# A change to a kernel

A Trainium2 kernel in raw Bass. Each change is traced through the code before it is run; then its result is given, and at the end why.

## The inputs

The reference program's inputs, by name, type and shape:

~~~text
x: float32 [16, 128, 1024]
ctx_4096: float32 [16, 128, 1024]
g_xattn: float32 [1]
g_ffn: float32 [1]
L0_xattn_weight: float32 [128, 128, 3]
L0_ffn_gate_w: float32 [1024, 8]
L0_ffn_up_w: float32 [1024, 2048]
L0_ffn_down_w: float32 [2048, 1024]
L0_ffn_fc1_w: float32 [1024, 512]
L0_ffn_fc2_w: float32 [512, 1024]
L0_ffn_expert_w: float32 [512, 512]
L0_ffn_ln_gamma: float32 [1024]
L0_ffn_ln_beta: float32 [1024]
~~~

## The kernel

This version passes the check below. Parts that the changes do not touch are left out, as marked.

~~~python
from contextlib import ExitStack
import concourse.bass as bass
from concourse import mybir
ALU = mybir.AluOpType
ACT = mybir.ActivationFunctionType
AX = mybir.AxisListType
F32 = mybir.dt.float32
F16 = mybir.dt.float16
BF16 = mybir.dt.bfloat16
I32 = mybir.dt.int32
P = 128
LN_EPS = 1e-5
# ... lines 13 to 17 left out
WX, WG, WF1, WUP, W2E, WDN = range(6)
LO, HI = 0, 1
GROUP = 42
ORDER = [*(c for i in range(42) for c in (i, 43 + i, 86 + i)), 42, 85]
def flamingo_block(nc, x, ctx, g_xattn, g_ffn, w_xattn, w_gate, w_up, w_down, w_fc1, w_fc2,
                   w_expert, ln_gamma, ln_beta, out):
    B, C, T = x.shape
    IT = w_up.shape[1]
    LT = w_fc1.shape[1]
    NE = w_gate.shape[2]
    KB = T // P
    LAT = LT * P
    BB = 4
    NB = B // BB
    TOK = BB * C
    UT = LT + IT
    HALF = T // 2
    PAIR = TOK // 2
    G = 3
    NR = 4
    NSLOT = NR + G
    NT = T // P
    CTX = (NT + 1) * P
# ... lines 41 to 46 stand in the diff
        def ps(name, shape):
            return es.enter_context(nc.psum_tensor(name, shape, F32))
        def sem(name):
            return es.enter_context(nc.semaphore(name))
        pair_dram = nc.dram_tensor("pair_scratch", (UT, P, 2 * KB * P), F16, kind="Internal").ap()
        sim_dram = nc.dram_tensor("sim_scratch", (G, D), F32, kind="Internal").ap()
        big = sb("big", [P, IT * T], F32)
        def up_raw(it):
            return big[:, it * T:(it + 1) * T].rearrange("p (k i) -> p k i", k=KB)
        dn = big[:, :].bitcast(F16).rearrange("p (c s h) -> p c s h", c=IT, s=2)
        fc1_at = (IT - 2 * LT) * T
        fc1_flat = big[:, fc1_at:fc1_at + LT * T]
        fc1_raw = fc1_flat.rearrange("p (t k i) -> p t k i", t=LT, k=KB)
        fc2_raw = big[:, fc1_at + LT * T:].rearrange("p (m h) -> p m h", m=LT)
        w2_raw = sb("w2", [P, LT, T], F32)
        w2 = w2_raw[:, :, :].bitcast(F16).rearrange("p l (s h) -> p l s h", s=2)
        prod_first = [w2_raw[:, 2, :], w2_raw[:, 3, :]]
        gate = sb("gate", [P, KB, 2 * NE], F16)
        wx = sb("wx", [P, G, 2, P], F16)
        xT_f = sb("xT", [P, KB * TOK], F32)
        xT = xT_f[:, :].bitcast(F16).rearrange("p (k s t) -> p k s t", k=KB, s=2)
        hid = sb("hid", [P, IT * TOK], F32)
        hT = hid[:, :].bitcast(F16).rearrange("p (i s t) -> p i s t", i=IT, s=2)
# ... lines 70 to 73 left out
        wx_raw = hid[:, at + T:at + T + G * P]
        gate_raw = hid[:, at + T + G * P:at + T + G * P + KB * NE].rearrange("p (k e) -> p k e", k=KB)
# ... lines 76 to 89 left out
        u_buf = sb("u_buf", [P, G, T], F32)
# ... lines 91 to 97 left out
        U = [u_buf[:, :, :].bitcast(F16).rearrange("p g (s t) -> p g s t", s=2),
             lgb[:, 0:G * T].bitcast(F16).rearrange("p (g s t) -> p g s t", g=G, s=2)]
        U_first = [u_buf[:, :, :], lgb[:, 0:G * T].rearrange("p (g t) -> p g t", g=G)]
        S_first = [[sides_a[:, :], y[:, :], side_a[:, :]], [hid[:, (2 + k) * T:(3 + k) * T] for k in range(G)],
                   [big[:, (5 + k) * T:(6 + k) * T] for k in range(G)]]
# ... lines 103 to 116 left out
        nmx = sb("nmx", [P, IT], F32)
        fro = sb("fro", [P, LT + IT], F32)
# ... lines 119 to 139 left out
        psP = ps("psP", [P, G, HALF])
        psM = ps("psM", [P, 512])
        up_bank = [psS[:, 0:512], psS[:, 512:1024], psR[:, 0:512], psR[:, 512:1024]]
        turn_bank = [psP[:, 2, :], psM[:, :]]
        norm_at = {WX: psP[:, 2, 8:10], WF1: psM[:, 500:501], WUP: psM[:, 0:IT], W2E: psM[:, 501:502],
                   WDN: psP[:, 2, 1:2]}
        def slot(t):
            s = t % NSLOT
            return ring[:, s] if s < NR else slot_u[:, s - NR]
        const_rdy = sem("const_rdy")
        small_in, g_in, gb_in = sem("small_in"), sem("g_in"), sem("gb_in")
        e_in, f2_in, f1_in = sem("e_in"), sem("f2_in"), sem("f1_in")
        upraw_in = [sem(f"upraw_in{k}") for k in range(IT // 2)]
        dnraw_in = [sem(f"dnraw_in{k}") for k in range(IT)]
        dnsq_in = [sem(f"dnsq_in{k}") for k in range(IT - 2)]
# ... lines 155 to 157 left out
        ctx_first_in = [sem(f"ctx_first_in{k}") for k in range(BB)]
        sim_in = [sem(f"sim_in{k}") for k in range(2)]
        sim_first = [sem(f"sim_first{k}") for k in range(BB)]
        simrow_out, edge_out = sem("simrow_out"), sem("edge_out")
        ring_in = [sem(f"ring_in{k}") for k in range(NR)]
        slot_out = [sem(f"slot_out{k}") for k in range(NSLOT)]
        out_done = sem("out_done")
        tanh_rdy = sem("tanh_rdy")
        amax_rdy, amax_all, scale_rdy = sem("amax_rdy"), sem("amax_all"), sem("scale_rdy")
        wx_hi, wx_rdy, gate_hi, gate_w_rdy = sem("wx_hi"), sem("wx_rdy"), sem("gate_hi"), sem("gate_w_rdy")
        w2_done, w2_out, w2_rdy, w2_sq = sem("w2_done"), sem("w2_out"), sem("w2_rdy"), sem("w2_sq")
        w2_hi, w2_lo = sem("w2_hi"), sem("w2_lo")
        fc1_hi, fc1_rdy = sem("fc1_hi"), sem("fc1_rdy")
        stg_hi, stg_rdy = sem("stg_hi"), sem("stg_rdy")
        dn_sq, dn_hi = sem("dn_sq"), sem("dn_hi")
        dn_rdy = sem("dn_rdy")
        prod1, prod0, prod_used = sem("prod1"), sem("prod0"), sem("prod_used")
        s0_rdy, nrm_rdy, simo_rdy = sem("s0_rdy"), sem("nrm_rdy"), sem("simo_rdy")
        var_rdy = [sem(f"var_rdy{k}") for k in range(3)]
# ... lines 177 to 182 stand in the diff
        xp_hi, xp_rdy, turn_begun, turned = sem("xp_hi"), sem("xp_rdy"), sem("turn_begun"), sem("turned")
        home_rdy = sem("home_rdy")
        up_done, up_evac = sem("up_done"), sem("up_evac")
        relu_rdy, sq_hid, h_hi, h_rdy = sem("relu_rdy"), sem("sq_hid"), sem("h_hi"), sem("h_rdy")
        l_hi = sem("l_hi")
        gate_done, rw_rdy = sem("gate_done"), sem("rw_rdy")
        s_done, r_done, s_evac, r_evac = sem("s_done"), sem("r_done"), sem("s_evac"), sem("r_evac")
        y_nrm, y_fin = sem("y_nrm"), sem("y_fin")
        r_half, nrm_half, fin_half = sem("r_half"), sem("nrm_half"), sem("fin_half")
        EARLY = NSLOT - NR
        W2_SPLIT = {8: (0, 1), 9: (1, 2), 12: (2, 3), 13: (3, 4)}
        DN_SQUARE = {1: (0,), 2: (1,), 3: (2,), 4: (3, 14), 5: (4, 15), 6: (5, 6), 7: (7, 8), 8: (9,), 9: (10,),
                     10: (11,), 11: (12, 13)}
        SQUARED = [c for t in sorted(DN_SQUARE) for c in DN_SQUARE[t]]
        DN_ROW = [2, 3, 4, 5, 6, 7, 2, 3, 4, 5, 6, 7, 4, 5]
        SUM_T, SCALE_T = 11, 13
        DN_SPLIT = {13: (0, 2), 14: (2, 4), 15: (4, 6), 16: (6, 8), 17: (8, 10), 18: (10, 12), 19: (12, 13)}
        DN_LATE = range(13, IT)
        SIM_T = (3, 6, 9, 12)
        SIM_FIRST = (4, 7, 9, 12)
        CTX_FIRST = {4: 1, 7: 2, 9: 3}
        COS_T = 13
        X_T = 8
        XATTN_AT, XATTN_FIRST = (5, 0, 0, 0), (12, 12, 10, 6)
        def out_of(t):
# ... lines 208 to 214 stand in the diff
        def s_of(m, j):
            return S_first[j % 3] if isinstance(m, int) and m == 0 else S_block[min(j, 1)]
        def s_sem(m, j):
            return sim_first[j] if isinstance(m, int) and m == 0 else sim_in[min(j, 1)]
        def b_of(m, j):
            return j % 2 if isinstance(m, int) and m == 0 else 0
        def dn_first(c):
            return hid[:, DN_ROW[c] * T:(DN_ROW[c] + 1) * T] if c < IT - 2 else dn_raw(c)
        def dn_raw(c):
            if c < IT - 2:
                return big[:, (c + 2) * T:(c + 3) * T]
            return lgb[:, LT * TOK + (c - IT + 2) * T:LT * TOK + (c - IT + 3) * T]
        block = es.enter_context(nc.Block())
        @block.sync
        def _(sp):
            def ahead(value):
                return value if isinstance(value, int) else sp.snap(sp.to_reg(value))
            def load_x(m, j):
                sp.dma_start(x_buf[j], x[bass.ds(BB * m + j, 1)].rearrange("o p t -> p (o t)"))\
                    .then_inc(x_in[j % (BB - 1)], 16)
            def store_out(n, j):
                sp.wait_ge(y_fin, ahead(BB * n + j + 1))
                sp.dma_start(out[bass.ds(BB * n + j, 1)].rearrange("o p t -> p (o t)"), y[:, :])\
                    .then_inc(out_done, 16)
            def load_ctx(m, j):
                q = BB * m + j
                if j > 0:
                    sp.wait_ge(prod_used, ahead(2 * q))
                sp.dma_start(scr_a[:, :], ctx[bass.ds(q, 1)].rearrange("o p t -> p (o t)"))\
                    .then_inc(ctx_in, 16)
            def store_sims(m):
                sp.wait_ge(simo_rdy, ahead(m + 1))
                for g, k in ((0, 0), (1, 1), (2, 0)):
# ... lines 248 to 253 stand in the diff
                    sp.dma_start(s_of(m, j)[k][0:G * GROUP, :],
                                 rows.rearrange("(a g) t -> a g t", a=1).broadcast_to([GROUP, G, T]))\
                        .then_inc(s_sem(m, j), 16)
                    sp.dma_start(s_of(m, j)[k][G * GROUP:, :], rows[ends, :]).then_inc(s_sem(m, j), 16)
            def sims_used(m, j):
                q = BB * m + j
                by_vector, by_pool = ahead(2 * (q - BB) + 2), ahead(q - BB + 1)
                sp.wait_ge(f_lo_v, by_vector)
                sp.wait_ge(f_lo_p, by_pool)
            def turn(m, j):
                sp.wait_ge(xp_rdy, ahead(BB * (m - 1) + j + 1))
                sp.sem_inc(turn_begun, 1)
                sp.dma_start_transpose(xT[:, :, :, P * j:P * j + P].rearrange("p k s t -> p (k s) t"),
                                       x_pair.rearrange("p k s i -> p (k s i)")).then_inc(turned, 16)
            def load_tile(t):
                sp.dma_start(ring_f[:, t % NR, :].bitcast(F16), pair_dram[t]).then_inc(ring_in[t % NR], 16)
            def store_tile(t):
                sp.dma_start(pair_dram[t], slot(t).rearrange("p s k i -> p (s k i)"))\
# ... lines 272 to 279 left out
            def first_up_half():
                sp.wait_ge(p_done, 2 * BB)
                for c in (IT - 2, IT - 1):
# ... lines 283 to 288 left out
                for it in range(IT):
                    sp.wait_ge(stg_rdy, it + 1)
                    store_tile(LT + it)
                    if 5 <= it < 13:
                        load_dn_first(it + 1)
                    if it >= 2:
                        load_dn(it - 2)
                    if it == 2:
                        load_ctx(1, 0)
                        sp.wait_ge(w2_done, LT)
# ... lines 299 to 303 left out
            def first_sims(m):
# ... lines 305 to 309 left out
                load_sims(m, 0)
# ... lines 311 to 330 left out
            def down_half(n, phase_a, first=False):
                m = n + 1
                for j in range(BB):
# ... lines 334 to 338 left out
                    if j == 0:
                        tiles, rows = ahead(UT * m), ahead(IT * m)
                        sp.wait_ge(up_done, tiles)
                        sp.wait_ge(h_rdy, rows)
# ... lines 343 to 346 left out
                        load_sims(m, 1)
                    else:
                        if j < BB - 1:
                            sims_used(m, j)
                            load_sims(m, j + 1)
                        store_out(n, j - 1)
                    if first and j == 0:
                        sp.wait_ge(dn_rdy, IT)
                        sp.dma_start(gam, ln_gamma.rearrange("(a h) -> a h", a=1).broadcast_to([P, T]))\
                            .then_inc(gb_in, 16)
                        sp.dma_start(bet, ln_beta.rearrange("(a h) -> a h", a=1).broadcast_to([P, T]))\
# ... lines 358 to 365 left out
                            load_tile(t)
                        sp.wait_ge(home_rdy, ahead(q - BB))
                        load_tile(0)
                    turn(m, j)
            def load_up(k):
                sp.dma_start(big[:, 2 * k * T:(2 * k + 2) * T], w_up[:, 2 * k:2 * k + 2].rearrange("p a t -> p (a t)"))\
                    .then_inc(upraw_in[k], 16)
            for j in range(BB):
                sp.dma_start(ctx_first[j], ctx[j]).then_inc(ctx_first_in[j], 16)
            sp.dma_start(ET, w_expert).then_inc(e_in, 16)
            sp.dma_start(fc2_raw, w_fc2.rearrange("(m p) h -> p m h", p=P)).then_inc(f2_in, 16)
            for j in range(BB):
                sp.dma_start(home[:, j, :], x[j]).then_inc(x_first_in[j], 16)
            sp.dma_start(wx_raw, w_xattn).then_inc(small_in, 16)
            sp.dma_start(gate_raw, w_gate).then_inc(small_in, 16)
            sp.wait_ge(const_rdy, 1)
            sp.dma_start(sim_dram[0, 0:1].rearrange("(a t) -> a t", a=1), zeros[0:1, 0:1]).then_inc(edge_out, 16)
            store_sims(0)
# ... lines 384 to 401 stand in the diff
                load_up(k)
            for t in range(LT):
                store_tile(t)
            first_up_half()
            down_half(0, True, first=True)
            with sp.Fori(1, NB - 1) as n:
                up_half(n, True)
                down_half(n, True)
            up_half(NB - 1, False)
            down_half(NB - 1, False)
            sp.wait_ge(out_done, 16 * (B + 1))
        @block.gpsimd
        def _(pool):
            def products(m, j):
                q = BB * m + j
                pool.wait_ge(ctx_in, 16 * (q - BB + 1))
                pool.wait_ge(prod_used, 2 * q - 1)
                pool.tensor_tensor(sides_a[:, :], scr_a[:, 0:T], scr_a[:, P:CTX], ALU.mult)
                pool.drain().then_inc(prod1, 1)
                pool.tensor_tensor(scr_a[:, :], scr_a[:, :], scr_a[:, :], ALU.mult).then_inc(prod0, 1)
            def weigh(m, j):
                first = isinstance(m, int) and m == 0
                q = BB * m + j
                pool.wait_ge(f_rdy, q + 1)
                pool.wait_ge(s_sem(m, j), sims_loads(m, j))
# ... lines 427 to 433 stand in the diff
                for k in T_ORDER:
                    rows = s_of(m, j)[k]
                    pool.tensor_tensor(rows, f_b[b_of(m, j)][:, k:k + T], rows, ALU.mult).then_inc(t_rdy, 1)
            def f_lo(m, j):
                q, b, k = BB * m + j, b_of(m, j), T_ORDER[0]
                pool.wait_ge(f_hi, G * (q - BB) + 1)
                pool.tensor_tensor(U[b][:, k, 1, :], s_of(m, j)[k], U[b][:, k, 0, :], ALU.subtract)\
                    .then_inc(f_lo_p, 1)
            def finish(n, j):
                pool.wait_ge(y_nrm, BB * n + j + 1)
                pool.tensor_tensor(y[:, :], y[:, :], gam, ALU.mult)
                pool.drain()
                pool.tensor_tensor(y[:, :], y[:, :], home[:, j, :], ALU.add)
                pool.drain().then_inc(y_fin, 1)
            def keep(m, j):
                pool.wait_ge(xn_rdy, BB * m + j + 1)
                pool.tensor_tensor(home[:, j, :], x_buf[j], bet, ALU.add).then_inc(home_rdy, 1)
            def move_w2(l0, l1):
# ... lines 452 to 518 left out
        def _(act):
# ... lines 520 to 525 left out
            def f_rows(m, j):
                first = isinstance(m, int) and m == 0
                q, f = BB * m + j, f_b[b_of(m, j)][:, 1:T + 1]
                act.wait_ge(rs_rdy[LX], q + 1)
                if first:
                    act.wait_ge(const_rdy, 1)
                    if j >= 2:
                        act.wait_ge(t_rdy, G * (j - 1))
                        act.wait_ge(t_first, j - 1)
                    act.activation(f, home[:, j, :], ACT.Identity, bias=rs_x[:, 1, j:j + 1],
                                   scale=rs_x[:, 0, j:j + 1]).then_inc(f_rdy, 1)
                else:
                    act.wait_ge(t_rdy, G * q)
                    act.activation(f, x_buf[j], ACT.Identity, bias=rs[:, LX, 1:2],
                                   scale=rs[:, LX, 0:1]).then_inc(f_rdy, 1)
            def f_his(m, j):
                q, b = BB * m + j, b_of(m, j)
                act.wait_ge(p_done, 2 * q)
                for n, k in enumerate(T_ORDER):
                    act.wait_ge(t_rdy, G * q + n + 1)
                    act.activation(U[b][:, k, 0, :], s_of(m, j)[k], ACT.Copy).then_inc(f_hi, 1)
# ... lines 547 to 557 left out
            def first_xt_hi(j, h):
                act.wait_ge(tr_done, 2 * j + h + 1)
                act.activation(xT[:, 4 * h:4 * h + 4, 0, P * j:P * j + P],
                               turn_bank[h].rearrange("p (k t) -> p k t", k=4), ACT.Copy).then_inc(xt_hi, 1)
# ... lines 562 to 572 left out
            def up_half(n, phase_a, first=False):
                m = n + 1
                for t in range(UT):
# ... lines 576 to 580 left out
                    else:
                        i = IT * n + t - LT
# ... lines 583 to 586 left out
                    if first and EARLY + t < IT:
# ... lines 588 to 595 left out
                    if phase_a and t == X_T:
                        std(LX, BB * m)
                        f_rows(m, 0)
                    if phase_a and t == COS_T:
                        norms(m)
                    if first:
                        for l in range(*W2_SPLIT.get(t, (0, 0))):
                            w2_split_hi(l)
                        for c in DN_SQUARE.get(t, ()):
                            act.wait_ge(dnsq_in[c] if c < IT - 2 else dnraw_in[c], 16)
# ... lines 606 to 629 left out
            def tile_hi(it):
                act.activation(slot(LT + it)[:, 0], up_raw(it), ACT.Copy, scale=wsc[:, WUP:WUP + 1])\
                    .then_inc(stg_hi, 1)
            def down_half(n, phase_a, first=False):
                m = n + 1
                for j in range(BB):
# ... lines 636 to 638 left out
                    if phase_a:
                        if j < BB - 1:
                            std(LX, BB * m + j + 1)
                            f_rows(m, j + 1)
# ... lines 643 to 664 left out
            def up_square(it):
                act.wait_ge(upraw_in[it // 2], 16)
                act.drain()
                act.activation(squares, up_raw(it), ACT.Square, accum_out=nmx[:, it:it + 1])
            def w2_evac(l):
                act.wait_ge(w2_done, l + 1)
                if l == 2:
                    act.wait_ge(prod_used, 2 * BB)
                act.activation(w2_raw[:, l, :], (psS if l % 2 == 0 else psR)[:, :], ACT.Copy)\
                    .then_inc(w2_out, 1)
            def w2_squares(l):
                act.drain()
                act.activation(squares.rearrange("p k i -> p (k i)"), w2_raw[:, l, :], ACT.Square,
                               accum_out=fro[:, l:l + 1])
                act.drain().then_inc(w2_sq, 1)
            def ctx_squares(j):
                act.wait_ge(prod1, j + 1)
                act.activation(ctx_first[j], ctx_first[j], ACT.Square).then_inc(prod0, 1)
            act.dma_start(g_col[:, 0:1], g_xattn.rearrange("(a b) -> a b", a=1).broadcast_to([P, 1]))\
                .then_inc(g_in, 16)
            act.dma_start(g_col[:, 1:2], g_ffn.rearrange("(a b) -> a b", a=1).broadcast_to([P, 1]))\
                .then_inc(g_in, 16)
            act.wait_ge(g_in, 32)
            act.activation(th[:, :], g_col[:, :], ACT.Tanh).then_inc(tanh_rdy, 1)
# ... lines 689 to 695 stand in the diff
            f_rows(0, 0)
            f_rows(0, 1)
            w2_evac(1)
            act.wait_ge(scale_rdy, 1)
# ... lines 700 to 742 stand in the diff
            act.wait_ge(scale_rdy, 3)
            for it in range(EARLY):
                tile_hi(it)
            up_half(0, True, first=True)
            down_half(0, True, first=True)
            with act.Fori(1, NB - 1) as n:
                up_half(n, True)
                down_half(n, True)
            up_half(NB - 1, False)
            down_half(NB - 1, False)
        @block.vector
        def _(dve):
            def half_stats(k, src, h):
                dve.bn_stats(st[:, k, h, :], src[:, HALF * h:HALF * h + HALF])
            def stats(k, src, mvk, sdk, halves=(0, 1)):
                for h in halves:
                    half_stats(k, src, h)
                dve.drain()
# ... lines 761 to 778 left out
            def sums(m, j):
# ... lines 780 to 786 left out
                rows = ctx_first[j] if first else scr_a[:, :]
                dve.tensor_reduce(s0[:, j, :], rows.rearrange("p (i c) -> p i c", c=P), AX.X, ALU.add)\
# ... lines 789 to 805 left out
                dve.drain()
                for k in range(2):
                    dve.reciprocal(nt[:, k, :, 0:NT], nt[:, k, :, 0:NT])
                dve.drain()
                if not (isinstance(m, int) and m == 0):
                    dve.wait_ge(simrow_out, 48 * m)
                dve.tensor_tensor(simo[:, 0], s1[:, :, :], nt[:, 0, :, 0:NT], ALU.mult)
                dve.tensor_tensor(simo[:, 1], s0[:, :, 0:NT], nt[:, 1, :, 0:NT], ALU.mult)
                dve.drain().then_inc(simo_rdy, 1)
            def fc1_los(t0, t1):
                for t in range(t0, t1):
                    dve.wait_ge(fc1_hi, t + 1)
                    dve.scalar_tensor_tensor(out=slot(t)[:, 1], in0=fc1_raw[:, t], scalar=wsc[:, WF1:WF1 + 1],
                                             in1=slot(t)[:, 0], op0=ALU.mult, op1=ALU.subtract)\
                        .then_inc(fc1_rdy, 1)
            def f_los(m, j):
                q, b = BB * m + j, b_of(m, j)
                for n, k in enumerate(T_ORDER[1:]):
# ... lines 824 to 835 stand in the diff
                first = isinstance(m, int) and m == 0
                q = BB * m + j
                xr = home[:, j, :] if first else x_buf[j]
                for h in range(2):
                    xh = xr[:, HALF * h:HALF * h + HALF]
                    dve.wait_ge(p_done, 2 * q + h + 1)
                    dve.scalar_tensor_tensor(out=xh, in0=psP[:, h, :], scalar=c_first if first else c_x, in1=xh,
                                             op0=ALU.mult, op1=ALU.add).then_inc(comb, 1)
                dve.drain()
                normalise(L1, q, xr, 2.0 ** LOG_ACT)
            def x_stats(m, j):
                dve.wait_ge(x_in[j % (BB - 1)], x_loads(m, j))
                normalise(LX, BB * m + j, x_buf[j], 2.0 ** LOG_ACT)
            def x_stats_first():
                for j in range(BB):
                    dve.wait_ge(x_first_in[j], 16)
                    for h in range(2):
                        dve.bn_stats(st_x[:, j, h, :], home[:, j, HALF * h:HALF * h + HALF])
# ... lines 854 to 926 left out
            def tile_lo(it):
                dve.wait_ge(stg_hi, it + 1)
                dve.scalar_tensor_tensor(out=slot(LT + it)[:, 1], in0=up_raw(it), scalar=wsc[:, WUP:WUP + 1],
                                         in1=slot(LT + it)[:, 0], op0=ALU.mult, op1=ALU.subtract)\
# ... lines 931 to 939 left out
            def down_scale():
                norm_scale(WDN, 5)
                dve.tensor_scalar(coef[:, 4:5], wp[:, WUP:WUP + 1], wp[:, WUP:WUP + 1],
# ... lines 943 to 946 left out
            def up_half(n, phase_a, first=False):
                m = n + 1
                for t in range(UT):
# ... lines 950 to 955 left out
                    else:
                        i = IT * n + t - LT
# ... lines 958 to 965 left out
                    if first and EARLY + t < IT:
# ... lines 967 to 980 left out
                    if first and t == SUM_T:
                        dve.wait_ge(dn_sq, IT)
                        norm_sum(WDN, LT, LT + IT)
# ... lines 984 to 989 left out
            def down_half(n, phase_a, first=False):
                m = n + 1
                for j in range(BB):
# ... lines 993 to 995 left out
                    if phase_a:
                        if j < BB - 1:
                            x_stats(m, j + 1)
                        combine(m, j)
# ... lines 1000 to 1007 left out
            def last_rows():
# ... lines 1009 to 1018 left out
                for h in range(2):
                    cols = slice(HALF * h, HALF * h + HALF)
# ... lines 1021 to 1028 left out
            x_stats_first()
            dve.wait_ge(small_in, 32)
            dve.tensor_reduce(amx[:, WX:WX + 1], wx_raw, AX.X, ALU.max, apply_absolute_value=True)
            dve.tensor_reduce(amx[:, WG:WG + 1], gate_raw, AX.XY, ALU.max, apply_absolute_value=True)
            dve.drain().then_inc(amax_rdy, 1)
            dve.wait_ge(amax_all, 1)
            dve.tensor_copy(amr[:, WX:WG + 1], norm_at[WX])
            dve.drain()
            pow2(WX, WG + 1, amr[:, WX:WG + 1], 2.0 ** -23, 0.0)
            dve.drain().then_inc(scale_rdy, 1)
            dve.wait_ge(tanh_rdy, 1)
            dve.tensor_scalar(c_x, wp[:, WX:WX + 1], th[:, 0:1], 2.0 ** -(LOG_ACT + LOG_W), ALU.mult, ALU.mult)
            dve.tensor_scalar(c_first, th[:, 0:1], 2.0 ** -LOG_ACT, None, ALU.mult)
            dve.drain()
            dve.wait_ge(wx_hi, 1)
            dve.scalar_tensor_tensor(out=wx[:, :, 1, :], in0=wx_raw.rearrange("p (g o) -> p g o", g=G),
                                     scalar=wsc[:, WX:WX + 1], in1=wx[:, :, 0, :], op0=ALU.mult,
                                     op1=ALU.subtract).then_inc(wx_rdy, 1)
            dve.wait_ge(gate_hi, 1)
# ... lines 1048 to 1068 stand in the diff
                first_xt_lo(j, 1)
            dve.wait_ge(amax_all, 3)
            dve.tensor_reduce(amr[:, WUP:WUP + 1], norm_at[WUP], AX.X, ALU.max)
            dve.drain()
            pow2(WUP, WUP + 1, amr[:, WUP:WUP + 1], 2.0 ** -24, 63.5)
            dve.drain().then_inc(scale_rdy, 1)
            for it in range(EARLY):
                tile_lo(it)
            dve.wait_ge(w2_sq, LT)
            norm_sum(W2E, 0, LT)
            norm_scale(W2E, 4)
            dve.tensor_scalar(coef[:, 5:6], wp[:, WF1:WF1 + 1], wp[:, W2E:W2E + 1], wp[:, WG:WG + 1],
                              ALU.mult, ALU.mult)
            dve.drain()
            dve.tensor_scalar(c_r, coef[:, 5:6], 2.0 ** -(2 * LOG_ACT + 3 * LOG_W + LAT_SHIFT), None, ALU.mult)
            dve.drain().then_inc(scale_rdy, 1)
            up_half(0, True, first=True)
            down_half(0, True, first=True)
            with dve.Fori(1, NB - 1) as n:
# ... lines 1088 to 1092 left out
        def _(pe):
            def norm_over_rows(k, n, turn):
                pe.wait_ge(amax_rdy, turn)
                sums = nmx[:, :] if k == WUP else amx[:, k:k + n]
                pe.matmul(norm_at[k], ones_f[:, :], sums, start=True, stop=True,
                          skip_group_check=True).then_inc(amax_all, 1)
            def xattn(m, j):
                q, b = BB * m + j, b_of(m, j)
                pe.wait_ge(f_lo_v, 2 * (q - BB) + 2)
                pe.wait_ge(f_lo_p, q - BB + 1)
                pe.wait_ge(comb, 2 * q)
                for h in range(2):
                    for k in range(G):
                        for n, (w, v) in enumerate(((0, 0), (0, 1), (1, 0))):
                            mm = pe.matmul(psP[:, h, :], wx[:, k, w, :], U[b][:, k, v, HALF * h:HALF * h + HALF],
                                           start=(k == 0 and n == 0), stop=(k == G - 1 and n == 2))
                    mm.then_inc(p_done, 1)
            def xattn_first(j):
                pe.wait_ge(t_rdy, G * (j + 1))
                pe.wait_ge(t_first, j + 1)
                if j == 0:
                    pe.wait_ge(small_in, 32)
# ... lines 1115 to 1121 stand in the diff
            def turn_first(j, h):
                if h == 0:
                    pe.wait_ge(xn_rdy, j + 1)
                if j > 0:
                    pe.wait_ge(xt_rdy, 2 * (j - 1) + h + 1)
                else:
                    pe.wait_ge(scale_rdy, h + 1)
                for k in range(4):
                    mm = pe.transpose(turn_bank[h][:, P * k:P * k + P],
                                      scr[j % 2][:, P * (4 * h + k):P * (4 * h + k) + P], ident[:, :])
                mm.then_inc(tr_done, 1)
            def tile(rows, t, cols):
                for k in range(KB):
                    for a, b in ((0, 0), (0, 1), (1, 0)):
                        mm = pe.matmul(up_bank[t % NR][:, cols], rows[:, a, k, :], xT[:, k, b, cols],
                                       start=(k == 0 and a == 0 and b == 0), stop=(k == KB - 1 and a == 1),
                                       skip_group_check=True)
# ... lines 1139 to 1148 stand in the diff
                    pe.wait_ge(up_evac, t - NR + 1)
                    tile(slot(t), t, slice(0, TOK)).then_inc(up_done, 1)
                    if t == SCALE_T + 1:
                        norm_over_rows(WDN, 1, 5)
                gates(0)
            def up_half(n):
                pe.wait_ge(turned, 16 * BB * n)
                for t in range(UT):
                    pe.wait_ge(ring_in[t % NR], 16 * ((n - 1) * (UT // NR) + t // NR + 1))
                    if t >= NR:
                        pe.wait_ge(up_evac, UT * n + t - NR + 1)
                    else:
                        pe.wait_ge(s_evac if t < 2 else r_evac, BB * n)
                    tile(ring[:, t % NR], t, slice(0, TOK)).then_inc(up_done, 1)
                gates(n)
            def gates(n):
                if not (isinstance(n, int) and n == 0):
                    pe.wait_ge(rw_rdy, n)
                for j in range(BB):
# ... lines 1168 to 1174 left out
            def shared(j, i0, i1, first=False):
                mm = None
                for i in range(i0, i1):
                    if first:
                        pe.wait_ge(dn_rdy, i + 1)
                    for a, b in ((0, HI), (0, LO), (1, HI)):
                        for h in range(2):
                            mm = pe.matmul(psS[:, HALF * h:HALF * h + HALF], hT[:, i, a, P * j:P * j + P],
                                           dn[:, i, b, HALF * h:HALF * h + HALF],
                                           start=(i == 0 and a == 0 and b == HI),
                                           stop=(i == IT - 1 and a == 1))
# ... lines 1186 to 1195 left out
            def down_half(n, phase_a, first=False):
                m = n + 1
                for j in range(BB):
                    q = BB * n + j
                    if j == 0:
                        pe.wait_ge(up_evac, UT * (n + 1) - 2)
                        pe.wait_ge(h_rdy, IT * (n + 1) - 2)
# ... lines 1203 to 1211 left out
                    if j == 0:
                        shared(j, done, IT - 2, first)
                        done = IT - 2
                        pe.wait_ge(h_rdy, IT * (n + 1))
                    shared(j, done, IT, first and j == 0).then_inc(s_done, 1)
# ... lines 1217 to 1219 left out
                        pe.wait_ge(up_evac, UT * (n + 1))
                    if not phase_a and j == BB - 1:
                        for h in range(2):
                            routed(j, 0, LT, (h,)).then_inc(r_half, 1)
                        continue
                    routed(j, 0, LT).then_inc(r_done, 1)
            def expert_fc2(l):
                pe.wait_ge(e_in, 16)
                pe.wait_ge(f2_in, 16)
                if l >= 2:
                    pe.wait_ge(w2_out, l - 1)
                acc = psS if l % 2 == 0 else psR
                for k in range(LT):
                    for h in range(2):
                        mm = pe.matmul(acc[:, HALF * h:HALF * h + HALF], ET[:, k, P * l:P * l + P],
                                       fc2_raw[:, k, HALF * h:HALF * h + HALF],
                                       start=(k == 0), stop=(k == LT - 1))
                mm.then_inc(w2_done, 1)
            pe.wait_ge(const_rdy, 1)
# ... lines 1239 to 1267 stand in the diff
            down_half(0, True, first=True)
            with pe.Fori(1, NB - 1) as n:
                up_half(n)
                down_half(n, True)
            up_half(NB - 1)
            down_half(NB - 1, False)
def by_tile(w):
    rows, cols = w.shape
    return w.reshape(rows // P, P, cols // P, P).transpose(1, 2, 0, 3).reshape(P, cols // P, rows)
def kernel(**inputs):
    import numpy as np
    import concourse.bacc as bacc
    from concourse.bass_utils import run_bass_kernel_spmd as run
    x, ctx, w_xattn = inputs["x"], inputs["ctx_4096"], inputs["L0_xattn_weight"]
    w_gate, w_fc1, w_expert = inputs["L0_ffn_gate_w"], inputs["L0_ffn_fc1_w"], inputs["L0_ffn_expert_w"]
    B, C, T = x.shape
    spots = np.arange(P)[:, None] * (T // P) + np.arange(T // P + 1)
    ctx_rows = np.pad(ctx, ((0, 0), (0, 0), (0, 1))).transpose(0, 2, 1)[:, spots].reshape(B, P, -1)
    laid = {
# ... lines 1287 to 1294 left out
        "w_fc1": by_tile(w_fc1),
# ... lines 1296 to 1310 left out
~~~

## The check

Each version is built for the chip and then run in the instruction-level simulator with its race detector on. The run must end, and the outputs must be finite and agree with the reference within bounds. A version can fail by a data race, a semaphore race, a deadlock, NaN or inf, wrong values, a read of memory that it has not written, or a refusal by the build. The simulator fills memory that was never written with NaN and refuses most reads of bytes that still belong to an earlier tile.

## Change 1, to the kernel above

~~~diff
--- before.py
+++ after.py
@@ -41,6 +41,7 @@
     D = B * T + 16
     S_IN = 16 * 2 * G
     T_ORDER = (2, 0, 1)
+    T_FIRST = (0, 2, 1)
     with ExitStack() as es:
         def sb(name, shape, dt):
             return es.enter_context(nc.sbuf_tensor(name, shape, dt))
@@ -177,6 +178,7 @@
         std_rdy = [sem(f"std_rdy{k}") for k in range(3)]
         rs_rdy = [sem(f"rs_rdy{k}") for k in range(3)]
         f_rdy, t_rdy, f_hi, f_lo_v, f_lo_p = sem("f_rdy"), sem("t_rdy"), sem("f_hi"), sem("f_lo_v"), sem("f_lo_p")
+        s_copied = sem("s_copied")
         t_first = sem("t_first")
         p_done, comb = sem("p_done"), sem("comb")
         xn_rdy, tr_done, xt_hi, xt_rdy = sem("xn_rdy"), sem("tr_done"), sem("xt_hi"), sem("xt_rdy")
@@ -208,7 +210,7 @@
             return slot_out[t % NSLOT], 16 * (t // NSLOT + 1)
         def sims_loads(m, j):
             if isinstance(m, int) and m == 0:
-                return S_IN
+                return 64
             return S_IN * m if j == 0 else S_IN * (G * m - G + j)
         def x_loads(m, j):
             return 16 * (2 * m - 1 + j // (BB - 1)) if j % (BB - 1) == 0 else 16 * m
@@ -248,6 +250,14 @@
                     row = sim_dram[g][bass.ds(BB * T * m + (1 if g == 0 else 0), BB * T)]
                     sp.dma_start(row.rearrange("(j p i) -> p j i", j=BB, p=P), simo[:, k])\
                         .then_inc(simrow_out, 16)
+            def load_first_sims(j):
+                rows = sim_dram[:, T * j:T * j + T]
+                S = S_first[j % 3]
+                sp.dma_start(S[0][0:G * GROUP, :],
+                             rows.rearrange("(a g) t -> a g t", a=1).broadcast_to([GROUP, G, T]))\
+                    .then_inc(sim_first[j], 16)
+                for k, ends in enumerate((slice(0, 2), slice(0, 3, 2), slice(1, 3))):
+                    sp.dma_start(S[k][G * GROUP:, :], rows[ends, :]).then_inc(sim_first[j], 16)
             def load_sims(m, j):
                 rows = sim_dram[:, bass.ds((BB * m + j) * T, T)]
                 for k, ends in enumerate((slice(0, 2), slice(0, 3, 2), slice(1, 3))):
@@ -384,18 +394,19 @@
             sp.wait_ge(simrow_out, 48)
             sp.wait_ge(edge_out, 16)
             for j in range(3):
-                load_sims(0, j)
+                load_first_sims(j)
+            sp.dma_start(fc1_flat, w_fc1.rearrange("p t k -> p (t k)")).then_inc(f1_in, 16)
             sp.wait_ge(t_rdy, G)
             sp.wait_ge(t_first, 1)
-            load_sims(0, 3)
+            load_first_sims(3)
             for k in range(2):
-                load_up(k)
-            sp.wait_ge(w2_done, LT)
-            for k in range(6, 8):
                 load_up(k)
             sp.wait_ge(t_rdy, 3 * G)
             sp.wait_ge(t_first, 3)
             for k in range(2, 4):
+                load_up(k)
+            sp.wait_ge(w2_done, LT)
+            for k in range(6, 8):
                 load_up(k)
             for k in range(4, 6):
                 sp.wait_ge(fc1_rdy, 2 * (k - 3))
@@ -427,7 +438,9 @@
                 if first and j >= 2:
                     pool.wait_ge(p_done, 2 * (j - 1))
                 if first:
-                    for n, k in enumerate(T_ORDER[0:2]):
+                    for n, k in enumerate(T_FIRST[0:2]):
+                        if n == 1:
+                            pool.wait_ge(s_copied, 2 * j + 1)
                         pool.tensor_tensor(U_first[j % 2][:, k, :], f_b[j % 2][:, k:k + T], s_of(m, j)[k],
                                            ALU.mult).then_inc(t_rdy, n + 1)
                     return
@@ -689,7 +702,6 @@
             for j in range(BB):
                 ctx_squares(j)
             norms(0)
-            act.dma_start(fc1_flat, w_fc1.rearrange("p t k -> p (t k)")).then_inc(f1_in, 16)
             act.wait_ge(var_rdy[LX], BB)
             act.activation(sd_x[:, 1, :], sd_x[:, 0, :], ACT.Sqrt).then_inc(std_rdy[LX], BB)
             w2_evac(0)
@@ -700,43 +712,43 @@
             act.activation(wx[:, :, 0, :], wx_raw.rearrange("p (g o) -> p g o", g=G), ACT.Copy,
                            scale=wsc[:, WX:WX + 1]).then_inc(wx_hi, 1)
             act.activation(gate[:, :, 0:NE], gate_raw, ACT.Copy, scale=wsc[:, WG:WG + 1]).then_inc(gate_hi, 1)
+            f_rows(0, 2)
             act.wait_ge(f1_in, 16)
             act.activation(fc1_junk, fc1_flat, ACT.Square, accum_out=amx[:, WF1:WF1 + 1])
             act.drain().then_inc(amax_rdy, 1)
-            w2_evac(2)
-            f_rows(0, 2)
-            for l in range(3):
-                w2_squares(l)
             f_rows(0, 3)
             std(L1, 0)
             x1_normal(0, 0)
-            w2_evac(3)
+            w2_evac(2)
+            for l in range(3):
+                w2_squares(l)
             act.wait_ge(scale_rdy, 2)
             for t in range(LT):
                 act.activation(slot(t)[:, 0], fc1_raw[:, t], ACT.Copy, scale=wsc[:, WF1:WF1 + 1])\
                     .then_inc(fc1_hi, 1)
             first_xt_hi(0, 0)
             first_xt_hi(0, 1)
-            w2_squares(3)
             std(L1, 1)
             x1_normal(0, 1)
             for it in range(0, 4):
                 up_square(it)
+            w2_evac(3)
+            w2_squares(3)
             first_xt_hi(1, 0)
             first_xt_hi(1, 1)
             std(L1, 2)
             x1_normal(0, 2)
-            for it in range(12, IT):
+            for it in range(4, 8):
                 up_square(it)
+            first_xt_hi(2, 0)
+            first_xt_hi(2, 1)
             std(L1, 3)
             x1_normal(0, 3)
-            first_xt_hi(2, 0)
-            first_xt_hi(2, 1)
-            for it in range(4, 6):
+            for it in range(12, IT):
                 up_square(it)
             first_xt_hi(3, 0)
             first_xt_hi(3, 1)
-            for it in range(6, 12):
+            for it in range(8, 12):
                 up_square(it)
             act.drain().then_inc(amax_rdy, 1)
             act.wait_ge(p_done, 2 * BB)
@@ -824,12 +836,17 @@
                     dve.wait_ge(f_hi, G * (q - BB) + n + 2)
                     dve.tensor_tensor(U[b][:, k, 1, :], s_of(m, j)[k], U[b][:, k, 0, :], ALU.subtract)\
                         .then_inc(f_lo_v, 1)
+            def copy_sims(j):
+                dve.wait_ge(s_sem(0, j), sims_loads(0, j))
+                for k in T_FIRST[1:]:
+                    dve.tensor_copy(s_of(0, j)[k][0:G * GROUP, :], s_of(0, j)[0][0:G * GROUP, :])\
+                        .then_inc(s_copied, 1)
             def weigh_last(j):
                 dve.wait_ge(f_rdy, j + 1)
-                dve.wait_ge(s_sem(0, j), sims_loads(0, j))
                 if j >= 2:
                     dve.wait_ge(p_done, 2 * (j - 1))
-                k = T_ORDER[2]
+                k = T_FIRST[2]
+                dve.drain()
                 dve.tensor_tensor(U_first[j % 2][:, k, :], f_b[j % 2][:, k:k + T], s_of(0, j)[k],
                                   ALU.mult).then_inc(t_first, 1)
             def combine(m, j):
@@ -1048,21 +1065,24 @@
             dve.scalar_tensor_tensor(out=gate[:, :, NE:2 * NE], in0=gate_raw, scalar=wsc[:, WG:WG + 1],
                                      in1=gate[:, :, 0:NE], op0=ALU.mult, op1=ALU.subtract)\
                 .then_inc(gate_w_rdy, 1)
+            copy_sims(0)
             weigh_last(0)
+            copy_sims(1)
             weigh_last(1)
+            copy_sims(2)
             combine(0, 0)
             weigh_last(2)
             norm_scale(WF1, 2)
             dve.drain().then_inc(scale_rdy, 1)
+            copy_sims(3)
+            fc1_los(0, LT)
+            combine(0, 1)
             weigh_last(3)
-            combine(0, 1)
             first_xt_lo(0, 0)
             first_xt_lo(0, 1)
-            fc1_los(0, 2)
             combine(0, 2)
             first_xt_lo(1, 0)
             first_xt_lo(1, 1)
-            fc1_los(2, LT)
             combine(0, 3)
             for j in range(2, BB):
                 first_xt_lo(j, 0)
@@ -1115,7 +1135,7 @@
                 else:
                     pe.wait_ge(comb, 2 * j)
                 for h in range(2):
-                    for n, k in enumerate(T_ORDER):
+                    for n, k in enumerate(T_FIRST):
                         mm = pe.matmul(psP[:, h, :], wx_raw[:, P * k:P * k + P],
                                        U_first[j % 2][:, k, HALF * h:HALF * h + HALF], start=(n == 0), stop=(n == G - 1))
                     mm.then_inc(p_done, 1)
@@ -1139,10 +1159,9 @@
                 return mm
             def first_up_half():
                 pe.wait_ge(xt_rdy, 2 * BB)
+                norm_over_rows(WUP, IT, 3)
                 for t in range(LT):
                     tile(slot(t), t, slice(PAIR, TOK)).then_inc(up_done, 1)
-                    if t == 0:
-                        norm_over_rows(WUP, IT, 3)
                 norm_over_rows(W2E, 1, 4)
                 for t in range(LT, UT):
                     pe.wait_ge(stg_rdy, t - LT + 1)
@@ -1239,29 +1258,27 @@
             expert_fc2(0)
             expert_fc2(1)
             norm_over_rows(WX, 2, 1)
+            xattn_first(0)
             expert_fc2(2)
-            xattn_first(0)
-            expert_fc2(3)
             norm_over_rows(WF1, 1, 2)
             xattn_first(1)
             turn_first(0, 0)
             turn_first(0, 1)
+            expert_fc2(3)
             xattn_first(2)
             turn_first(1, 0)
             turn_first(1, 1)
             xattn_first(3)
+            turn_first(2, 0)
+            turn_first(2, 1)
             pe.wait_ge(xt_rdy, 4)
             pe.wait_ge(w2_out, LT)
-            for t in range(2):
+            for t in range(LT):
                 pe.wait_ge(fc1_rdy, t + 1)
                 tile(slot(t), t, slice(0, PAIR))
-            turn_first(2, 0)
-            turn_first(2, 1)
-            for t in range(2, LT):
-                pe.wait_ge(fc1_rdy, t + 1)
-                tile(slot(t), t, slice(0, PAIR))
-            turn_first(3, 0)
-            turn_first(3, 1)
+                if t == 1:
+                    turn_first(3, 0)
+                    turn_first(3, 1)
             pe.wait_ge(wx_rdy, 1)
             pe.wait_ge(gate_w_rdy, 1)
             first_up_half()
~~~

### Trace

1. Hunks in order:
   - New tuple `T_FIRST = (0, 2, 1)`.
   - New semaphore `s_copied`.
   - `sims_loads(0, j)` drops from S_IN = 96 to 64.
   - New `load_first_sims(j)` writes `S_first[j % 3]`, increments `sim_first[j]`.
   - SP start-up: calls it, takes over the `fc1_flat` load (`f1_in`), reorders `load_up`.
   - Pool `weigh`, first batch: order `T_FIRST`, one wait on `s_copied`.
   - Activation: loses the fc1 DMA; moves `f_rows`, `w2_evac`, `w2_squares`, `up_square`.
   - Vector: new `copy_sims`; `weigh_last` loses its `s_sem` wait, gains a drain; main sequence reordered.
   - PE: `xattn_first` uses `T_FIRST`; `norm_over_rows(WUP, IT, 3)`, `expert_fc2`, tiles and turns move (psS, psR, psP, psM).

2. Does 64 match the loads? `load_first_sims` issues one broadcast into `S[0][0:126]` and three two-row loads into rows 126 and 127 of `S[0..2]`. Four DMAs of 16 give 64, and each `sim_first[j]` serves one j. The full sum is awaited, as the Trainium skill's DMA page asks, since partial values say nothing about which bytes landed.

3. Are all rows of `S[1]` and `S[2]` written before they are read? `copy_sims(j)` waits for 64 and copies rows 0..125 of `S[0]` to k = 2, then k = 1. The three broadcasts used to be identical; only the ends differ, and those still arrive by DMA. The copies are F32, 126 partitions starting at 0, on Vector in SBUF: legal.

4. Does Pool read `S[2]` too soon? Its n = 0 takes k = 0, DMA-written. At n = 1 it takes k = 2 after `s_copied >= 2 * j + 1`. For j = 0, 1, 3 the thresholds are 1, 3, 7; value 2j+1 is exactly the k = 2 copy of that j, all increments coming from one engine in sequence. Pool's own `s_sem` wait covers rows 126 and 127.

5. Does Vector read `S[1]` while its copy is still in the pipe? The Trainium skill's VectorE page warns that a same-engine read after write is not safe by itself. `weigh_last` has `dve.drain()` just before its multiply. Its lost `s_sem` wait is now in `copy_sims(j)`, which precedes every `weigh_last(j)`: sequence 0, 0, 1, 1, 2, combine, 2, 3, fc1, combine, 3.

6. Can the j = 3 load overwrite live rows? It reuses `S_first[0]`. SP waits `t_rdy >= 3` (Pool increments 1 + 2 for j = 0, after reading k = 0 and k = 2) and `t_first >= 1` (after the copy source read and the k = 1 multiply). `copy_sims(3)` follows that load through `sim_first[3]`, so Pool's old read of `S[2]` is ordered too. `S_first[2]` is `big` 5T..8T; `load_up(2)` and `(3)`, at 4T..8T, still wait for 9 and 3.

7. Does the fc1 load land on live data? With IT = 16 and LT = 4, `fc1_at` is 8T: bytes of 8T..12T. `fc2_raw` is 12T..16T; the S rows end at 8T. It formerly went out after `norms(0)`; it now follows `simo_rdy` and `simrow_out`, a later point in that chain. `load_up(6)` and `(7)` at 12T..16T still follow `w2_done >= 4`; `load_up(4)`, `(5)` still follow `fc1_rdy` 2 and 4. Where `ctx_first` lies is left out.

8. Deadlock, early part. Activation issues wx_hi and gate_hi before `f_rows(0, 2)`, which needs `t_rdy` 3 and `t_first` 1. Vector reaches `copy_sims(0)` from those two, SP has already issued the three loads, and f_rdy 1 and 2 came earlier. So Pool and Vector finish j = 0. PE passes norm WX, `xattn_first(0)`, and fc2(2) with `w2_out` 1. `combine(0, 0)` needs p_done 2 and then Activation's `std(L1, 0)`, which sits behind `f_rows(0, 3)`: that needs `t_rdy` 6 and `t_first` 2, both produced from work Vector issued before `combine(0, 0)`. No cycle.

9. Middle part. Activation's scale_rdy 2 needs `weigh_last(2)` (f_rdy 3, p_done 2) and PE's WF1 norm, which follows Activation's amax_rdy 2. Vector's `fc1_los(0, 4)` needs four fc1_hi, issued straight after scale_rdy 2. `combine(0, 1)` needs p_done 4 from `xattn_first(1)` (t_first 2, comb 2) and `std(L1, 1)`, behind `first_xt_hi(0, *)`, hence PE's turns with xn_rdy 1 and scale_rdy 2. Then `weigh_last(3)` has f_rdy 4 and p_done 4. PE's fc2(3) needs `w2_out` 2, already there; `xattn_first(2)` needs t_first 3 and comb 4.

10. Last part. `turn_first(1, *)` needs xt_rdy 1 and 2: `first_xt_lo(0, *)` follows `weigh_last(3)`. `std(L1, 2)` sits behind up_square 0..3, `w2_evac(3)` and `first_xt_hi(1, *)`: all available. `turn_first(2, *)` needs xt_rdy 3 and 4, issued before `combine(0, 3)`, and `xattn_first(3)` needs t_rdy 12, t_first 4, comb 6. `std(L1, 3)` follows. up_square(12..15) needs upraw 6, 7 after w2_done 4. `turn_first(3, *)` needs xt_rdy 5, 6 after `combine(0, 3)`; the two tiles ahead of it need fc1_rdy 2. It closes without a cycle.

11. PSUM. fc2(2) writes psS after `w2_out` 1, fc2(3) writes psR after 2; the tiles follow `w2_out` 4. Norm WUP into psM comes after `xt_rdy >= 8`, so every read of `turn_bank[1]` is past. Norm WF1 at psM[500] is read before scale_rdy 2, which `turn_first(0, 1)` awaits. Norm WX in psP bank 2 is likewise guarded by scale_rdy 1. `xattn_first` writes banks 0 and 1 of psP behind comb 2j.

12. Could moved scratch writes hit live data? `squares` and `fc1_junk` are defined in left-out lines. In the old order they already ran beside live `f_b`, `scr` and U buffers, so the printed moves expose no new overlap. `prod_used` still guards `w2_evac(2)`.

13. Values: PE sums k over `T_FIRST` with matching `wx_raw` columns and U rows, start and stop by n; only the order of summation changes. `f_rows(0, 2)` overwrites `f_b[0]` after all j = 0 readers finish.

14. Nothing found survives. The riskiest new access is Vector's read of `S[1]` fresh from its own copy, closed by `dve.drain()`; next is Pool's read of `S[2]`, closed by `pool.wait_ge(s_copied, 2 * j + 1)`. The forecast is a pass, with the hidden buffer placements as remaining doubt.

Verdict before the run: it passes the check (chance of passing: 83 in 100).

### Result

The version passed the check. It also gave the right result on a Trainium2 chip.

## Why change 1 passed

A near version failed with a data race:

~~~text
PsumBankConflict: PSUM bank conflict (core 0): PE WRITE(psM) and the earlier DVE READ(psM) both use PSUM bank 7, partitions 0-31, and nothing orders them: the earlier instruction is DVE instruction #122 and engine PE is only synchronized with DVE instructions through #120.
Prior Instruction I-2225 : DVE TensorTensor wait:S[xt_hi]>=8 out=[dt.float16@xT_set+4992:[[8192, 128], [1024, 4], [1, 128]]] in=[dt.float32@psM_set:[[512, 128], [1, 512]], dt.float16@xT_set+4480:[[8192, 128], [1024, 4], [1, 128]]] op=AluOpType.subtract  update:S[xt_rdy]++1
[cut]
~~~

From that version to this one:

~~~diff
--- before.py
+++ after.py
@@ -1160,4 +1160,5 @@
             def first_up_half():
                 pe.wait_ge(xt_rdy, 2 * BB)
+                norm_over_rows(WUP, IT, 3)
                 for t in range(LT):
                     tile(slot(t), t, slice(PAIR, TOK)).then_inc(up_done, 1)
@@ -1279,5 +1280,4 @@
                     turn_first(3, 0)
                     turn_first(3, 1)
-            norm_over_rows(WUP, IT, 3)
             pe.wait_ge(wx_rdy, 1)
             pe.wait_ge(gate_w_rdy, 1)
~~~

The easiest place to break is `psM`, which is both `turn_bank[1]` and the target of `norm_over_rows(WUP, IT, 3)`. The Vector engine reads `turn_bank[1]` when it forms the low halves; the last read is for j = 3, h = 1, and its increment takes `xt_rdy` to 8. In the passing version the norm stands directly after `pe.wait_ge(xt_rdy, 2 * BB)`, so PE writes only after the eighth increment.

The near version put the norm after `turn_first(3, 1)`. There PE had waited only for `xt_rdy` 2·(3−1)+1+1 = 6. The norm's own wait, `amax_rdy` 3, is raised by Activation after `first_xt_hi(3, 1)`, and says nothing of Vector's read. The message shows this: the read waits `S[xt_hi]>=8` and updates `xt_rdy`, it is DVE #122, and PE is synchronized only through #120, likely the sixth increment.

The checker's rule in the message is bank × quadrant. The Trainium skill's PSUM page says the same: two engines on one bank × quadrant, even at different addresses, collide. The near version on a chip: not run.

The two accesses that step 14 names close in print: `copy_sims` precedes each `weigh_last`, whose `dve.drain()` orders its read of the copied rows, and `pool.wait_ge(s_copied, 2 * j + 1)` orders Pool's.

The trace in hindsight. Step 11 decided the point the near version exposes: "Norm WUP into psM comes after xt_rdy >= 8, so every read of `turn_bank[1]` is past." Step 14 named other accesses as riskiest, the fresh copies, and steps 4 and 5 close those with the right lines. The deadlock walk of steps 8 to 10 recounts correctly: 6 and 2 for `f_rows(0, 3)`, 12, 4 and 6 for `xattn_first(3)`, 5 and 6 for `turn_first(3, *)`.

Step 12 rested on a guess, since `squares` and `fc1_junk` are defined in left-out lines, and step 7 left the place of `ctx_first` open. The pass in the simulator settles both doubts for the check; the chip result was right as well.

To carry over. When a PE write into a shared PSUM bank is moved, check that the wait before it covers the last read of that bank by the other engine itself; a semaphore raised by a third engine whose waits do not cover that read, as `amax_rdy` is here, does not order it.
